# A change to a kernel

A Trainium2 kernel in raw Bass. Each change is traced through the code before it is run; then its result is given, and at the end why.

## The inputs

From the reference program:

~~~python
kernel_name = 'mk_macaron_d1_jaxref_r4_000b4e'
~~~

The reference program's inputs, by name, type and shape:

~~~text
L0_attn_x: float32 [4, 1024, 512]
L0_attn_wq: float32 [512, 512]
L0_attn_wk: float32 [512, 512]
L0_attn_wv: float32 [512, 512]
L0_attn_wo: float32 [512, 512]
L0_attn_inv_freq: float32 [16]
L0_ffn_W1: float32 [2048, 512]
L0_ffn_W2: float32 [512, 2048]
L0_ffn_W3: float32 [2048, 512]
~~~

## The kernel

This version passes the check below. Parts that the changes do not touch are left out, as marked.

~~~python
from contextlib import ExitStack
import numpy as np
import concourse.bass as bass
from concourse import mybir
FP32 = mybir.dt.float32
FP32R = mybir.dt.float32r
ALU = mybir.AluOpType
ACT = mybir.ActivationFunctionType
AX = mybir.AxisListType
B, S, D, HID = 4, 1024, 512, 2048
HEADS = 16
HD = D // HEADS
NF = HD // 2
P = 128
TOK = 512
TILES = B * S // TOK
SUBS = TOK // P
KT = D // P
HT = HID // P
POS = S // P
EPS = 1e-5
# ... lines 22 to 28 stand in the diff
    def mark(self, ins):
        ins.then_inc(self.sem, 1)
        self.k += 1
        return self.start + self.k
def wide(ap, dim, n):
    shape = list(ap.shape)
    shape[dim] = n
    return ap.broadcast_to(shape)
def build(nc, x, up_raw, w2t, attn_raw, inv_freq, hadamard, identity, out):
    ctx = ExitStack()
    with ctx:
        def sb(name, shape, dt=FP32):
            return ctx.enter_context(nc.sbuf_tensor(name, shape, dt))
        def sem(name):
            return ctx.enter_context(nc.semaphore(name))
        up_pairs = nc.dram_tensor("up_pairs", [HT, P, 2 * 2 * KT * P], FP32).ap()
        down_pairs = nc.dram_tensor("down_pairs", [HT, P, 2 * D], FP32).ap()
        w_attn = sb("w_attn", [P, 4, 2, KT, D], FP32R)
        w_up = sb("w_up", [P, 2, 2, 2, KT, P], FP32R)
        w_down = sb("w_down", [P, 2, 2, D], FP32R)
        xt = [sb(f"xt{i}", [P, 2, KT, TOK], FP32R) for i in range(2)]
        hid = sb("hid", [P, 2, 2, TOK], FP32R)
        gated = sb("gated", [P, 2, TOK])
        x_in = sb("x_in", [P, SUBS, D])
        x_mid = sb("x_mid", [P, SUBS, D])
        x_out = sb("x_out", [P, SUBS, D])
        tok = sb("tok", [P, 4 * SUBS, D])
        prod = sb("prod", [P, 2, 2 * HEADS * HD])
        scores = sb("scores", [P, HEADS, HEADS])
        head_max = sb("head_max", [P, HEADS])
        head_sum = sb("head_sum", [P, HEADS])
        cos_t = sb("cos_t", [P, TILES * SUBS, NF])
        sin_t = sb("sin_t", [P, TILES * SUBS, NF])
        ident = sb("ident", [P, P])
        hada = sb("hada", [P, P])
# ... lines 64 to 67 left out
        eps = sb("eps", [P, SUBS])
        mixed = sb("mixed", [P, HEADS, HD])
        carrier = sb("carrier", [P, 64])
        minus_half = sb("minus_half", [P, SUBS])
# ... lines 72 to 90 stand in the diff
        s_up_hi = sem("s_up_hi")
        s_up_lo = sem("s_up_lo")
        s_wattn = sem("s_wattn")
        s_up_done = sem("s_up_done")
        s_silu = sem("s_silu")
        s_h = sem("s_h")
        s_hid_hi = sem("s_hid_hi")
        s_hid_lo = sem("s_hid_lo")
        s_down_done = sem("s_down_done")
        s_added = sem("s_added")
# ... lines 101 to 103 left out
        s_ln = sem("s_ln")
        s_xt_ps = sem("s_xt_ps")
        s_xt_hi = sem("s_xt_hi")
        s_xt_lo = sem("s_xt_lo")
        s_wo = sem("s_wo")
        s_x2 = sem("s_x2")
        s_mid = sem("s_mid")
# ... lines 111 to 113 left out
        s_v = sem("s_v")
        s_shift = sem("s_shift")
        s_exp = sem("s_exp")
        s_attn = sem("s_attn")
        s_dve = sem("s_dve")
# ... lines 119 to 124 stand in the diff
        def _(sp):
            def up_slot(u):
                return w_up[:, u].rearrange("p a b c d -> p (a b c d)").bitcast(FP32)
            def down_slot(u):
# ... lines 129 to 160 stand in the diff
                sp.wait_ge(s_up_lo, j + 1)
                sp.dma_start(up_pairs[j], up_slot(u)).then_inc(s_up_stored[u], 16)
            for u in range(2):
                sp.wait_ge(s_up_stored[u], 8 * HT)
            def load_up(j, u):
                sp.dma_start(up_slot(u), slab(up_pairs, j)).then_inc(s_up_loaded[u], 16)
            def load_down(j, u):
                sp.dma_start(down_slot(u), slab(down_pairs, j)).then_inc(s_down_loaded[u], 16)
            def weights(b):
                with sp.Fori(0, HT // 2) as jj:
                    for u in range(2):
                        sp.wait_ge(s_up_done, HT * b + 2 * jj + u - 1)
# ... lines 173 to 221 stand in the diff
                            pe.wait_ge(s_up_hi, j + 1)
                            pe.wait_ge(s_up_lo, j + 1)
                        else:
                            pe.wait_ge(s_up_loaded[u], 16 * (HT // 2 * (b - 1) + jj + 1))
# ... lines 226 to 257 stand in the diff
                                   w_attn[:, m, 0, k, :], w_attn[:, m, 1, k, :], k == 0, k == KT - 1)
                return ins
            def qkv(i, X, ln, build, first):
                pe.wait_ge(s_xt_lo, 4 * (build + 1))
                for s in range(SUBS):
                    if s < 2:
                        if not first:
                            pe.wait_ge(s_x2, SUBS * (i - 1) + 2 * s + 2)
                    else:
                        pe.wait_ge(s_rope, SUBS * i + s - 1)
                    for m in (Q, K):
                        ins = project(m, gu[:, 2 * (s % 2) + m, :], X, s)
                    ins.then_inc(s_qk, 1)
                    if s == 1 and not first:
                        pe.wait_ge(s_ln, ln + 1)
                        transposes(lambda t: 12 + t, acc, range(KT))
# ... lines 274 to 286 stand in the diff
                    ins = nc.tensor.transpose(gu[:, k, s * P:(s + 1) * P], x_mid[:, s, k * P:(k + 1) * P], ident[:])
                ins.then_inc(s_xt_ps, 1)
            pe.wait_ge(s_xt_lo, 4)
            ffn(0, xt[0], False, first_block=True)
            pe.wait_ge(s_ln, 2)
            transposes(lambda s: 12 + s, acc, range(KT))
            pe.wait_ge(s_wattn, 4)
            qkv(0, xt[0], None, 1, True)
# ... lines 295 to 303 stand in the diff
                pe.wait_ge(s_xt_lo, 4 * e)
                ffn(2 * i - 1, xt[0], True, lambda: pe.wait_ge(s_attn, SUBS * i), lambda s: 2 * s)
                wo(i, e)
                pe.wait_ge(s_ln, l + 1)
                transposes(lambda s: 12 + s, acc, range(KT))
                qkv(i, xt[0], l + 1, e + 1, False)
                pe.wait_ge(s_xt_lo, 4 * (e + 3))
                pe.wait_ge(s_v, SUBS * (i + 1))
                ffn(2 * i, xt[1], not last, lambda: pe.wait_ge(s_ln, l + 3), lambda s: 12 + s)
            with pe.Fori(1, LAST) as i:
# ... lines 314 to 374 stand in the diff
                if wait:
                    act.wait_ge(s_up_done, n - 1)
                    act.wait_ge(s_up_stored[u], 16 * jj)
                nc.scalar.activation(w_up[:, u, 0].rearrange("p a b c -> p (a b c)"), prod[:, u, :], ACT.Copy).then_inc(s_up_hi, 1)
            up_high(0, 0, 0, False)
# ... lines 380 to 427 stand in the diff
            nc.gpsimd.memset(eps[:], EPS).then_inc(s_tabs, 1)
            nc.gpsimd.iota(scores[:].rearrange("p a b -> p (a b)")[:, 0:POS], pattern=[[P, POS]], base=0,
                           channel_multiplier=1, allow_small_or_imprecise_dtypes=True).then_inc(s_tabs, 1)
            pool.wait_ge(s_tabs, 3)
            def inverse_root(l):
                pool.wait_ge(s_var, l + 1)
                nc.gpsimd.tensor_tensor(rstd[:], mean_var[:, :, 1], eps[:], ALU.add).then_inc(s_eps, 1)
# ... lines 435 to 447 stand in the diff
            chain = Count(s_dve)
            def link(ins):
                dve.wait_ge(s_dve, chain.mark(ins))
            places = iter(range(1, 64))
            def small_copy():
                at = next(places)
                return nc.vector.tensor_copy(carrier[:, at:at + 1], carrier[:, 0:1])
# ... lines 455 to 493 stand in the diff
                if isinstance(slot, int):
                    return heads(tok[:, slot, :])
                return tok[:, bass.ds(slot, 1), :].rearrange("p o (h d) -> p (o h) d", h=HEADS)
            def qk_piece(s, g, half):
# ... lines 498 to 501 left out
            def pv_piece(s, g, half):
# ... lines 503 to 507 left out
            def qk_sum(g, half):
                return nc.vector.tensor_reduce(scores[:, 2 * g:2 * g + 2, :],
                                               prod[:, half, :].rearrange("p (h t d) -> p h t d", h=2, t=HEADS), AX.X, ALU.add)
            def pv_sum(s, g, half):
                return nc.vector.tensor_reduce(mixed[:, 2 * g:2 * g + 2, :],
                                               prod[:, half, :].rearrange("p (h d t) -> p h d t", h=2, d=HD), AX.X, ALU.add)
# ... lines 514 to 518 left out
            def row_sums(c):
                dve.wait_ge(s_exp, c + 1)
                dve.wait_ge(s_attn, c)
                link(nc.vector.tensor_reduce(head_sum[:], scores[:], AX.X, ALU.add))
# ... lines 523 to 567 stand in the diff
                x1, x2 = src[:, :, :, 0], src[:, :, :, 1]
                dst = tok[:, 2 * s:2 * s + 2, :].rearrange("p m (h e f) -> p (m h) e f", h=HEADS, e=2)
# ... lines 570 to 577 left out
                dve.wait_ge(s_dve, chain.start + chain.k)
                at = []
                for r, part, a, t in ((0, 0, x1, cos_t), (0, 1, x2, sin_t), (1, 0, x1, sin_t), (1, 1, x2, cos_t)):
                    ins = nc.vector.tensor_tensor(tmp(r, part), a, table(t), ALU.mult)
                    at.append(chain.mark(ins))
                dve.wait_ge(s_dve, at[1])
                nc.vector.tensor_tensor(dst[:, :, 0, :], tmp(0, 0), tmp(0, 1), ALU.subtract)
# ... lines 585 to 598 stand in the diff
            C1 = 6.28125
            C2 = float(np.float32(np.round((TWO_PI - C1) * 2.0 ** 21) / 2.0 ** 21))
            C3 = float(np.float32(TWO_PI - C1 - C2))
            LIMIT = float(np.float32(3.1415925))
            for table, quarter in ((sin_t, 0.0), (cos_t, 0.25)):
# ... lines 604 to 609 left out
                link(nc.vector.scalar_tensor_tensor(r, turns, -C3, r, ALU.mult, ALU.add))
                if quarter:
# ... lines 612 to 644 stand in the diff
            dve.wait_ge(s_trig, 2 * B)
            for s in range(SUBS):
                rope(0, s)
# ... lines 648 to 668 stand in the diff
                dve.wait_ge(s_freq_out, 16 * i)
                after_attention(i, l + 1)
                rope(i, 0)
                rope(i, 1)
                xt_low(xt[1], acc, e + 2)
                rope(i, 2)
                rope(i, 3)
                if not last:
                    dve.wait_ge(s_x, 16 * (i + 2))
                    layer_norm(x_in, normed, l + 2)
                carry(s_v, SUBS * (i + 1))
# ... lines 680 to 702 stand in the diff
        h = np.block([[h, h], [h, -h]]).astype(np.float32)
    return h
# ... lines 705 to 726 left out
~~~

## The check

Each version is built for the chip and then run in the instruction-level simulator with its race detector on. The run must end, and the outputs must be finite and agree with the reference within bounds. A version can fail by a data race, a semaphore race, a deadlock, NaN or inf, wrong values, a read of memory that it has not written, or a refusal by the build. The simulator fills memory that was never written with NaN and refuses most reads of bytes that still belong to an earlier tile. The race detector takes semaphore waits and drains, with what follows from them, as order. Queue order serves between TensorE's matmuls and transposes, except in the row-tile case below; on another engine it does not order a compute instruction's write after an earlier compute instruction's read, whatever the distance. It also counts as data races, when nothing orders them, two engines on one PSUM bank and 32-partition quadrant, reads included; two matmuls from different row tiles of one tiling mode into one bank and quadrant; and two Pool instructions in which different Q7 cores both read or both write the same 16 partitions, the cores being counted from each operand's start partition. A wait on an engine's compute instruction covers its earlier compute instructions. Most reads of SBUF or PSUM bytes last written under another tensor's name are refused, padding included.

## Change 1, to the kernel above

~~~diff
--- before.py
+++ after.py
@@ -22,7 +22,8 @@
 DOWN_SCALE = 0.5 / float(np.sqrt(HID))
 SCORE_SCALE = 1.0 / float(np.sqrt(HD))
 Q, K, V, O = range(4)
-ADDS_TILE = 4
+W2_CUTS = 4
+CUT = D // W2_CUTS
 class Count:
     def __init__(self, sem):
         self.sem, self.start, self.k = sem, 0, 0
@@ -72,19 +73,20 @@
         acc = ctx.enter_context(nc.psum_tensor("acc", [P, SUBS, TOK], FP32))
         gu = ctx.enter_context(nc.psum_tensor("gu", [P, 4, TOK], FP32))
         s_const = sem("s_const")
-        s_w2 = sem("s_w2")
+        s_w2 = [sem(f"s_w2_{c}") for c in range(W2_CUTS)]
         s_x = sem("s_x")
         s_attn_raw = [sem(f"s_attn_raw{m}") for m in range(4)]
         s_up_raw = [sem(f"s_up_raw{i}") for i in range(2)]
         s_up_loaded = [sem(f"s_up_loaded{i}") for i in range(2)]
         s_down_loaded = [sem(f"s_down_loaded{i}") for i in range(2)]
         s_up_stored = [sem(f"s_up_stored{i}") for i in range(2)]
-        s_down_stored = [sem(f"s_down_stored{i}") for i in range(2)]
+        s_down_stored = [sem(f"s_down_stored{i}") for i in range(KT)]
         s_freq_out = sem("s_freq_out")
         s_tabs = sem("s_tabs")
         s_trig = sem("s_trig")
         s_angle = sem("s_angle")
         s_fwht = sem("s_fwht")
+        s_fwht_pool = sem("s_fwht_pool")
         s_had_ps = sem("s_had_ps")
         s_down_hi = sem("s_down_hi")
         s_down_lo = sem("s_down_lo")
@@ -119,6 +121,12 @@
         s_pool = sem("s_pool")
         block = ctx.enter_context(nc.Block())
         LAST = TILES - 1
+        HALVES = (range(0, 2), range(2, 4))
+        ALL = range(SUBS)
+        def columns(subs):
+            return slice(subs[0] * P, (subs[-1] + 1) * P)
+        EVEN = ((3, 3, 2), (1, 3, 2, 2, 0))
+        DENSE = ((4, 4), (4, 4))
         x_v = x.rearrange("(i s p) d -> i p s d", p=P, s=SUBS)
         out_v = out.rearrange("(i s p) d -> i p s d", p=P, s=SUBS)
         @block.sync
@@ -129,32 +137,35 @@
                 return w_down[:, u].rearrange("p a n -> p (a n)").bitcast(FP32)
             def slab(pairs, j):
                 return pairs[bass.ds(j, 1)].rearrange("o p n -> p (o n)")
-            sp.dma_start(tok[:], w2t.rearrange("a p n -> p a n")).then_inc(s_w2, 16)
+            sp.dma_start(x_in[:], x_v[0]).then_inc(s_x, 16)
+            sp.dma_start(ident[:], identity).then_inc(s_const, 16)
+            for c in (W2_CUTS - 1, *range(W2_CUTS - 1)):
+                sp.dma_start(tok[:, :, c * CUT:(c + 1) * CUT],
+                             w2t[:, :, c * CUT:(c + 1) * CUT].rearrange("a p n -> p a n")).then_inc(s_w2[c], 16)
+                if c == 0:
+                    for j in range(2):
+                        sp.dma_start(prod[:, j, :], up_raw[j]).then_inc(s_up_raw[j], 16)
             sp.dma_start(hada[:], hadamard).then_inc(s_const, 16)
-            sp.dma_start(ident[:], identity).then_inc(s_const, 16)
             sp.dma_start(freq[:], wide(inv_freq.rearrange("(a f) -> a f", a=1), 0, P)).then_inc(s_freq_out, 16)
-            sp.dma_start(x_in[:], x_v[0]).then_inc(s_x, 16)
-            for j in range(2):
-                sp.dma_start(prod[:, j, :], up_raw[j]).then_inc(s_up_raw[j], 16)
             for a in range(HT):
                 sp.wait_ge(s_down_hi, a + 1)
                 sp.wait_ge(s_down_lo, a + 1)
-                sp.dma_start(down_pairs[a], down_slot(a % 2)).then_inc(s_down_stored[a % 2], 16)
-            for u in range(2):
-                sp.wait_ge(s_down_stored[u], 8 * HT)
+                sp.dma_start(down_pairs[a].rearrange("p (a n) -> p a n", a=2), xt[1][:, :, a % KT, :].bitcast(FP32))\
+                  .then_inc(s_down_stored[a % KT], 16)
+                if a == 1:
+                    for u in range(2):
+                        sp.wait_ge(s_down_stored[u], 16)
+                        sp.dma_start(down_slot(u), down_pairs[u]).then_inc(s_down_loaded[u], 16)
+            for u in range(KT):
+                sp.wait_ge(s_down_stored[u], 16 * HT // KT)
             for m in range(4):
                 sp.dma_start(tok[:, 4 * m:4 * m + 4, :], attn_raw[m]).then_inc(s_attn_raw[m], 16)
-            for j in range(2):
-                sp.dma_start(down_slot(j), down_pairs[j]).then_inc(s_down_loaded[j], 16)
             with sp.Fori(0, HT // 2 - 1) as jj:
                 for u in range(2):
                     sp.wait_ge(s_up_hi, 2 * jj + u + 1)
                     sp.wait_ge(s_up_lo, 2 * jj + u + 1)
                     sp.dma_start(slab(up_pairs, 2 * jj + u), up_slot(u)).then_inc(s_up_stored[u], 16)
-                    sp.dma_start(prod[:, u, :],
-                                 slab(up_raw, 2 * jj + u + 2)).then_inc(s_up_raw[u], 16)
-                    sp.wait_ge(s_down_done, 2 * jj + u + 1)
-                    sp.dma_start(down_slot(u), slab(down_pairs, 2 * jj + u + 2)).then_inc(s_down_loaded[u], 16)
+                    sp.dma_start(prod[:, u, :], slab(up_raw, 2 * jj + u + 2)).then_inc(s_up_raw[u], 16)
             for u in range(2):
                 j = HT - 2 + u
                 sp.wait_ge(s_up_hi, j + 1)
@@ -173,49 +184,35 @@
                         load_up(2 * jj + u, u)
                         sp.wait_ge(s_down_done, HT * b + 2 * jj + u - 1)
                         load_down(2 * jj + u, u)
-            sp.wait_ge(s_mid, 1)
-            sp.dma_start(x_in[:], x_v[1]).then_inc(s_x, 16)
-            def iteration(i, last):
-                weights(2 * i - 1)
-                if not last:
-                    sp.wait_ge(s_mid, i + 1)
-                    sp.dma_start(x_in[:].rearrange("p s d -> p s d"),
-                                 x_v[bass.ds(i + 1, 1)].rearrange("o p s d -> p (o s) d")).then_inc(s_x, 16)
-                weights(2 * i)
-                sp.wait_ge(s_added, SUBS * (2 * i + 1))
-                sp.dma_start(out_v[bass.ds(i - 1, 1)].rearrange("o p s d -> p (o s) d"), x_out[:]).then_inc(s_freq_out, 16)
-            with sp.Fori(1, LAST) as i:
-                iteration(i, False)
-            iteration(LAST, True)
-            weights(2 * TILES - 1)
-            sp.wait_ge(s_added, SUBS * 2 * TILES)
-            sp.dma_start(out_v[LAST], x_out[:]).then_inc(s_freq_out, 16)
-            sp.wait_ge(s_freq_out, 16 * (TILES + 1))
+            with sp.Fori(1, 2 * TILES + 1) as b:
+                weights(b)
         @block.tensor
         def _(pe):
             def products(o, w_hi, w_lo, m_hi, m_lo, first, last):
                 nc.tensor.matmul(o, w_hi, m_hi, start=first, stop=False)
                 nc.tensor.matmul(o, w_hi, m_lo, start=False, stop=False)
                 return nc.tensor.matmul(o, w_lo, m_hi, start=False, stop=last)
-            def up(n, u, X):
+            def up(n, u, X, cols):
                 for w in range(2):
                     for k in range(KT):
-                        ins = products(gu[:, 2 * u + w, :], w_up[:, u, 0, w, k, :], w_up[:, u, 1, w, k, :],
-                                       X[:, 0, k, :], X[:, 1, k, :], k == 0, k == KT - 1)
+                        ins = products(gu[:, 2 * u + w, cols], w_up[:, u, 0, w, k, :], w_up[:, u, 1, w, k, :],
+                                       X[:, 0, k, cols], X[:, 1, k, cols], k == 0, k == KT - 1)
                 ins.then_inc(s_up_done, 1)
-            def down(n, u, first, last):
+            def down(n, u, subs, first, last):
                 pe.wait_ge(s_hid_lo, n + 1)
-                for s in range(SUBS):
+                for s in subs:
                     ins = products(acc[:, s, :], hid[:, u, 0, s * P:(s + 1) * P], hid[:, u, 1, s * P:(s + 1) * P],
                                    w_down[:, u, 0, :], w_down[:, u, 1, :], first, last)
                 ins.then_inc(s_down_done, 1)
-            def transposes(src, bank, ks):
+            def transposes(src, bank, ks, subs=range(SUBS)):
                 for k in ks:
-                    for s in range(SUBS):
+                    for s in subs:
                         ins = nc.tensor.transpose(bank[:, k, s * P:(s + 1) * P], tok[:, src(s), k * P:(k + 1) * P], ident[:])
                     ins.then_inc(s_xt_ps, 1)
-            def ffn(b, X, build, before_build=None, src=None, first_block=False):
+            def ffn(b, X, build, before_build=None, src=None, first_block=False, subs=range(SUBS), build_subs=range(SUBS),
+                    added=None):
                 n0 = HT * b
+                cols = slice(subs[0] * P, (subs[-1] + 1) * P)
                 def slabs(j, jj, u, kind):
                     if kind == "up":
                         if first_block:
@@ -226,32 +223,33 @@
                     else:
                         pe.wait_ge(s_down_loaded[u], 16 * (HT // 2 * b + jj + 1))
                 slabs(0, 0, 0, "up")
-                up(n0, 0, X)
+                up(n0, 0, X, cols)
                 slabs(1, 0, 1, "up")
-                up(n0 + 1, 1, X)
+                up(n0 + 1, 1, X, cols)
                 if not first_block:
-                    pe.wait_ge(s_added, SUBS * b)
+                    pe.wait_ge(s_added, SUBS * b if added is None else added)
                 else:
+                    hadamard_products()
                     pe.wait_ge(s_down_lo, HT)
                     pe.wait_ge(s_down_hi, HT)
                 slabs(0, 0, 0, "down")
-                down(n0, 0, True, False)
+                down(n0, 0, subs, True, False)
                 with pe.Fori(1, HT // 2) as jj:
                     for u in range(2):
                         slabs(2 * jj + u, jj, u, "up")
                         pe.wait_ge(s_h, n0 + 2 * jj + u - 1)
-                        up(n0 + 2 * jj + u, u, X)
+                        up(n0 + 2 * jj + u, u, X, cols)
                         v = 1 - u
                         slabs(2 * jj + u - 1, jj - v, v, "down")
-                        down(n0 + 2 * jj + u - 1, v, False, False)
+                        down(n0 + 2 * jj + u - 1, v, subs, False, False)
                 if build:
                     before_build()
                     pe.wait_ge(s_h, n0 + HT - 1)
-                    transposes(src, gu, (0, 1))
+                    transposes(src, gu, (0, 1), build_subs)
                     pe.wait_ge(s_h, n0 + HT)
-                    transposes(src, gu, (2, 3))
+                    transposes(src, gu, (2, 3), build_subs)
                 slabs(HT - 1, HT // 2 - 1, 1, "down")
-                down(n0 + HT - 1, 1, False, True)
+                down(n0 + HT - 1, 1, subs, False, True)
             def project(m, o, X, s):
                 for k in range(KT):
                     ins = products(o, X[:, 0, k, s * P:(s + 1) * P], X[:, 1, k, s * P:(s + 1) * P],
@@ -274,13 +272,16 @@
                 for s in range(SUBS):
                     pe.wait_ge(s_rope, SUBS * i + s // 2 + 3)
                     project(V, gu[:, s, :], X, s).then_inc(s_v_ps, 1)
-            pe.wait_ge(s_const, 32)
-            pe.wait_ge(s_fwht, 1)
-            for a in range(HT):
-                if a >= 4:
-                    pe.wait_ge(s_down_hi, a - 3)
-                    pe.wait_ge(s_down_lo, a - 3)
-                nc.tensor.matmul(acc[:, a % 4, :], hada[:], tok[:, a, :], start=True, stop=True).then_inc(s_had_ps, 1)
+            def hadamard_products():
+                pe.wait_ge(s_const, 32)
+                pe.wait_ge(s_fwht, 1)
+                pe.wait_ge(s_fwht_pool, 1)
+                for a in range(HT):
+                    if a >= 4:
+                        pe.wait_ge(s_down_hi, a - 3)
+                        pe.wait_ge(s_down_lo, a - 3)
+                    nc.tensor.matmul(acc[:, a % 4, :], hada[:], tok[:, a, :], start=True, stop=True).then_inc(s_had_ps, 1)
+            pe.wait_ge(s_const, 16)
             pe.wait_ge(s_ln, 1)
             for k in range(KT):
                 for s in range(SUBS):
@@ -295,9 +296,9 @@
             pe.wait_ge(s_ln, 3)
             pe.wait_ge(s_v, SUBS)
             transposes(lambda s: 12 + s, gu, range(KT))
-            def wo(i, build):
+            def wo(i, build, subs=range(SUBS)):
                 pe.wait_ge(s_xt_lo, 4 * (build + 1))
-                for s in range(SUBS):
+                for s in subs:
                     project(O, gu[:, s, :], xt[1], s).then_inc(s_wo, 1)
             def iteration(i, last):
                 e, l = 3 + 4 * (i - 1), 3 + 3 * (i - 1)
@@ -314,61 +315,52 @@
                 iteration(i, False)
             iteration(LAST, True)
             e, l = 3 + 4 * LAST - 1, 3 + 3 * LAST - 1
-            pe.wait_ge(s_attn, SUBS * TILES)
+            pe.wait_ge(s_attn, SUBS * LAST + 2)
             pe.wait_ge(s_h, HT * (2 * TILES - 1))
-            transposes(lambda s: 2 * s, gu, range(KT))
-            wo(TILES, e)
-            pe.wait_ge(s_ln, l + 1)
-            pe.wait_ge(s_added, SUBS * (2 * TILES - 1))
-            transposes(lambda s: 12 + s, acc, range(KT))
-            pe.wait_ge(s_xt_lo, 4 * (e + 2))
-            pe.wait_ge(s_x2, SUBS * TILES)
-            ffn(2 * TILES - 1, xt[1], False)
+            transposes(lambda s: 2 * s, gu, range(KT), HALVES[0])
+            for half, subs in enumerate(HALVES):
+                wo(TILES, e + 2 * half, subs)
+                pe.wait_ge(s_ln, l + half + 1)
+                pe.wait_ge(s_added, SUBS * (2 * TILES - 1) + 2 * half)
+                transposes(lambda s: 12 + s, acc, range(KT), subs)
+                pe.wait_ge(s_xt_lo, 4 * (e + 2 * half + 2))
+                pe.wait_ge(s_x2, SUBS * LAST + 2 * (half + 1))
+                ffn(2 * TILES - 1 + half, xt[0], half == 0, lambda: pe.wait_ge(s_attn, SUBS * TILES), lambda s: 2 * s,
+                    subs=subs, build_subs=HALVES[1], added=SUBS * (2 * TILES - 1) + 2 * half)
         @block.scalar
         def _(act):
-            def silu(n, u, wait):
+            def silu(n, u, wait, cols=columns(ALL)):
                 act.wait_ge(s_up_done, n + 1)
                 if wait:
                     act.wait_ge(s_hid_lo, n - 1)
-                nc.scalar.activation(gated[:, u, :], gu[:, 2 * u, :], ACT.Silu).then_inc(s_silu, 1)
-            def hid_high(n, u, wait):
+                nc.scalar.activation(gated[:, u, cols], gu[:, 2 * u, cols], ACT.Silu).then_inc(s_silu, 1)
+            def hid_high(n, u, wait, cols=columns(ALL)):
                 act.wait_ge(s_h, n + 1)
                 if wait:
                     act.wait_ge(s_down_done, n - 1)
-                nc.scalar.activation(hid[:, u, 0, :], gated[:, u, :], ACT.Copy).then_inc(s_hid_hi, 1)
-            def xt_high(X, bank, build):
+                nc.scalar.activation(hid[:, u, 0, cols], gated[:, u, cols], ACT.Copy).then_inc(s_hid_hi, 1)
+            def xt_high(X, bank, build, cols=columns(ALL)):
                 for k in range(KT):
                     act.wait_ge(s_xt_ps, 4 * build + k + 1)
-                    nc.scalar.activation(X[:, 0, k, :], bank[:, k, :], ACT.Copy).then_inc(s_xt_hi, 1)
-            def ffn(b, attention):
-                n0 = HT * b
+                    nc.scalar.activation(X[:, 0, k, cols], bank[:, k, cols], ACT.Copy).then_inc(s_xt_hi, 1)
+            def ffn(b, attention, plan=EVEN, subs=ALL):
+                n0, cols = HT * b, columns(subs)
                 if attention is None:
                     with act.Fori(0, HT // 2) as jj:
                         for u in range(2):
-                            silu(n0 + 2 * jj + u, u, True)
-                            hid_high(n0 + 2 * jj + u, u, True)
+                            silu(n0 + 2 * jj + u, u, True, cols)
+                            hid_high(n0 + 2 * jj + u, u, True, cols)
                 else:
-                    with act.Fori(0, 2) as h:
-                        for j in range(HT // 2):
-                            silu(n0 + 8 * h + j, j % 2, True)
-                            hid_high(n0 + 8 * h + j, j % 2, True)
-                            if j == HT // 4:
+                    steps = len(plan[0]) + len(plan[1])
+                    with act.Fori(0, HT // steps) as h:
+                        for j in range(steps):
+                            silu(n0 + steps * h + j, j % 2, True, cols)
+                            hid_high(n0 + steps * h + j, j % 2, True, cols)
+                            if j == len(plan[0]):
                                 exp(attention + h)
             def exp(c):
                 act.wait_ge(s_shift, c + 1)
                 nc.scalar.activation(scores[:], scores[:], ACT.Exp, scale=SCORE_SCALE).then_inc(s_exp, 1)
-            act.wait_ge(s_angle, 1)
-            nc.scalar.activation(sin_t[:, 0:POS], sin_t[:, 0:POS], ACT.Sin).then_inc(s_trig, 1)
-            nc.scalar.activation(cos_t[:, 0:POS], cos_t[:, 0:POS], ACT.Sin).then_inc(s_trig, 1)
-            act.wait_ge(s_trig, 2)
-            for r in range(1, B):
-                nc.scalar.activation(sin_t[:, r * POS:(r + 1) * POS], sin_t[:, 0:POS], ACT.Copy).then_inc(s_trig, 1)
-                nc.scalar.activation(cos_t[:, r * POS:(r + 1) * POS], cos_t[:, 0:POS], ACT.Copy).then_inc(s_trig, 1)
-            for a in range(HT):
-                act.wait_ge(s_had_ps, a + 1)
-                if a >= 2:
-                    act.wait_ge(s_down_stored[a % 2], 16 * (a // 2))
-                nc.scalar.activation(w_down[:, a % 2, 0, :], acc[:, a % 4, :], ACT.Copy, scale=DOWN_SCALE).then_inc(s_down_hi, 1)
             xt_high(xt[0], gu, 0)
             def up_high(n, jj, u, wait):
                 act.wait_ge(s_up_raw[u], 16 * (jj + 1))
@@ -380,48 +372,83 @@
             up_high(1, 0, 1, False)
             for u in range(2):
                 silu(u, u, False)
+            for a in range(HT):
+                act.wait_ge(s_had_ps, a + 1)
+                if a >= KT:
+                    act.wait_ge(s_down_stored[a % KT], 16 * (a // KT))
+                nc.scalar.activation(xt[1][:, 0, a % KT, :], acc[:, a % 4, :], ACT.Copy, scale=DOWN_SCALE).then_inc(s_down_hi, 1)
+            for u in range(2):
                 hid_high(u, u, False)
+            act.wait_ge(s_angle, 1)
+            nc.scalar.activation(sin_t[:, 0:POS], sin_t[:, 0:POS], ACT.Sin).then_inc(s_trig, 1)
+            nc.scalar.activation(cos_t[:, 0:POS], cos_t[:, 0:POS], ACT.Sin).then_inc(s_trig, 1)
+            act.wait_ge(s_trig, 2)
+            for r in range(1, B):
+                nc.scalar.activation(sin_t[:, r * POS:(r + 1) * POS], sin_t[:, 0:POS], ACT.Copy).then_inc(s_trig, 1)
+                nc.scalar.activation(cos_t[:, r * POS:(r + 1) * POS], cos_t[:, 0:POS], ACT.Copy).then_inc(s_trig, 1)
+            for u in range(KT):
+                act.wait_ge(s_down_stored[u], 16 * HT // KT)
             with act.Fori(1, HT // 2) as jj:
                 for u in range(2):
                     up_high(2 * jj + u, jj, u, True)
                     silu(2 * jj + u, u, True)
                     hid_high(2 * jj + u, u, True)
+                    act.dma_start(w_down[:, u].rearrange("p a n -> p (a n)").bitcast(FP32),
+                                  down_pairs[bass.ds(2 * jj + u, 1)].rearrange("o p n -> p (o n)")).then_inc(s_down_loaded[u], 16)
             def move_x(i):
                 act.wait_ge(s_added, SUBS * (2 * i) if not isinstance(i, int) or i > 0 else SUBS)
                 act.wait_ge(s_ln, 3 + 3 * (i - 1) + 1 if not isinstance(i, int) or i > 0 else 2)
                 if not isinstance(i, int) or i > 0:
                     act.wait_ge(s_x2, SUBS * i)
                 nc.scalar.activation(x_mid[:], x_in[:], ACT.Copy).then_inc(s_mid, 1)
+            def load_x(i):
+                act.wait_ge(s_mid, i)
+                act.dma_start(x_in[:], x_v[i] if isinstance(i, int) else
+                              x_v[bass.ds(i, 1)].rearrange("o p s d -> p (o s) d")).then_inc(s_x, 16)
+            def store_out(i):
+                act.wait_ge(s_added, SUBS * (2 * i + 3))
+                act.dma_start(out_v[i] if isinstance(i, int) else
+                              out_v[bass.ds(i, 1)].rearrange("o p s d -> p (o s) d"), x_out[:]).then_inc(s_freq_out, 16)
             def values(i):
                 for s in range(SUBS):
                     act.wait_ge(s_v_ps, SUBS * i + s + 1)
                     nc.scalar.activation(tok[:, 8 + s, :], gu[:, s, :], ACT.Copy).then_inc(s_v, 1)
             xt_high(xt[0], acc, 1)
             move_x(0)
+            load_x(1)
             values(0)
             xt_high(xt[0], gu, 2)
-            for c in range(2):
-                exp(c)
-            def iteration(i, last):
+            def iteration(i, first, last):
                 e = 3 + 4 * (i - 1)
-                ffn(2 * i - 1, SUBS * (i - 1) + 2)
+                if first:
+                    ffn(1, 0, DENSE)
+                else:
+                    ffn(2 * i - 1, SUBS * (i - 1) + 2)
                 xt_high(xt[1], gu, e)
                 xt_high(xt[0], acc, e + 1)
                 move_x(i)
+                if not last:
+                    load_x(i + 1)
                 xt_high(xt[1], acc, e + 2)
                 values(i)
                 ffn(2 * i, SUBS * i)
                 if not last:
                     xt_high(xt[0], gu, e + 3)
-            with act.Fori(1, LAST) as i:
-                iteration(i, False)
-            iteration(LAST, True)
-            for c in (SUBS * TILES - 2, SUBS * TILES - 1):
-                exp(c)
+                store_out(i - 1)
+            iteration(1, True, False)
+            with act.Fori(2, LAST) as i:
+                iteration(i, False, False)
+            iteration(LAST, False, True)
             e = 3 + 4 * LAST - 1
-            xt_high(xt[1], gu, e)
-            xt_high(xt[1], acc, e + 1)
-            ffn(2 * TILES - 1, None)
+            for half, subs in enumerate(HALVES):
+                cols = columns(subs)
+                xt_high(xt[1], gu, e + 2 * half, cols)
+                xt_high(xt[0], acc, e + 2 * half + 1, cols)
+                ffn(2 * TILES - 1 + half, None if half else SUBS * LAST + 2, EVEN, subs)
+            for half, subs in enumerate(HALVES):
+                act.wait_ge(s_added, SUBS * (2 * TILES - 1) + 2 * (half + 1))
+                act.dma_start(out_v[LAST][:, subs[0]:subs[-1] + 1, :], x_out[:, subs[0]:subs[-1] + 1, :]).then_inc(s_freq_out, 16)
+            act.wait_ge(s_freq_out, 16 * (TILES + 2))
         @block.gpsimd
         def _(pool):
             nc.gpsimd.memset(minus_half[:], -0.5).then_inc(s_tabs, 1)
@@ -435,13 +462,30 @@
                 pool.wait_ge(s_eps, l + 1)
                 nc.gpsimd.tensor_tensor(rstd[:], rstd[:], minus_half[:], ALU.pow).then_inc(s_rstd, 1)
             inverse_root(0)
+            c = W2_CUTS - 1
+            pool.wait_ge(s_w2[c], 16)
+            sums = x_out[:].rearrange("p s n -> p (s n)")[:, 0:HT // 2 * CUT].rearrange("p (t n) -> p t n", n=CUT)
+            steps = 0
+            for st in (1, 2, 4, 8):
+                v = tok[:, :, c * CUT:(c + 1) * CUT].rearrange("p (g e t) n -> p g e t n", e=2, t=st)
+                for g in range(HT // (2 * st)):
+                    a, b = v[:, g, 0], v[:, g, 1]
+                    nc.gpsimd.tensor_tensor(sums[:, g * st:(g + 1) * st], a, b, ALU.add).then_inc(s_pool, 1)
+                    nc.gpsimd.tensor_tensor(b, a, b, ALU.subtract).then_inc(s_pool, 1)
+                    steps += 2
+                pool.wait_ge(s_pool, steps)
+                for g in range(HT // (2 * st)):
+                    nc.gpsimd.tensor_copy(v[:, g, 0], sums[:, g * st:(g + 1) * st]).then_inc(s_pool, 1)
+                    steps += 1
+                pool.wait_ge(s_pool, steps)
+            nc.gpsimd.memset(eps[:], EPS).then_inc(s_fwht_pool, 1)
             for m in range(4):
                 pool.wait_ge(s_attn_raw[m], 16)
                 raw = tok[:, 4 * m:4 * m + 4, :]
                 nc.gpsimd.tensor_copy(w_attn[:, m, 0], raw).then_inc(s_pool, 1)
-                pool.wait_ge(s_pool, m + 1)
+                pool.wait_ge(s_pool, steps + m + 1)
                 nc.gpsimd.tensor_tensor(w_attn[:, m, 1], raw, w_attn[:, m, 0].bitcast(FP32), ALU.subtract).then_inc(s_wattn, 1)
-            with pool.Fori(1, 3 + 3 * LAST) as l:
+            with pool.Fori(1, 4 + 3 * LAST) as l:
                 inverse_root(l)
         @block.vector
         def _(dve):
@@ -455,39 +499,38 @@
             def carry(sem, value):
                 dve.wait_ge(sem, value)
                 small_copy()
-            def h_and_low(n, u, wait, between, wait_dve=True):
+            def h_and_low(n, u, between, cols=columns(ALL)):
                 dve.wait_ge(s_silu, n + 1)
-                nc.vector.tensor_tensor(gated[:, u, :], gated[:, u, :], gu[:, 2 * u + 1, :], ALU.mult).then_inc(s_h, 1)
+                nc.vector.tensor_tensor(gated[:, u, cols], gated[:, u, cols], gu[:, 2 * u + 1, cols], ALU.mult).then_inc(s_h, 1)
                 between()
                 dve.wait_ge(s_hid_hi, n + 1)
-                nc.vector.tensor_tensor(hid[:, u, 1, :], gated[:, u, :], hid[:, u, 0, :].bitcast(FP32), ALU.subtract)\
+                nc.vector.tensor_tensor(hid[:, u, 1, cols], gated[:, u, cols], hid[:, u, 0, cols].bitcast(FP32), ALU.subtract)\
                     .then_inc(s_hid_lo, 1)
-            def xt_low(X, bank, build):
+            def xt_low(X, bank, build, cols=columns(ALL)):
                 for k in range(KT):
                     dve.wait_ge(s_xt_hi, 4 * build + k + 1)
-                    nc.vector.tensor_tensor(X[:, 1, k, :], bank[:, k, :], X[:, 0, k, :].bitcast(FP32), ALU.subtract)\
+                    nc.vector.tensor_tensor(X[:, 1, k, cols], bank[:, k, cols], X[:, 0, k, cols].bitcast(FP32), ALU.subtract)\
                         .then_inc(s_xt_lo, 1)
             def l_is_later(l):
                 return not isinstance(l, int) or l > 0
-            def layer_norm(src, dst, l):
-                for s in range(SUBS):
+            def layer_norm(src, dst, l, subs=ALL):
+                for s in subs:
                     at = chain.mark(nc.vector.bn_stats(stats[:, s, :], src[:, s, :]))
                 carry(s_dve, at)
                 if l_is_later(l):
                     carry(s_ln, l)
-                for s in range(SUBS):
+                for s in subs:
                     ins = nc.vector.bn_aggr(mean_var[:, s, :], stats[:, s, :])
                 ins.then_inc(s_var, 1)
                 dve.wait_ge(s_rstd, l + 1)
-                for s in range(SUBS):
+                for s in subs:
                     ins = nc.vector.tensor_scalar(dst(s), src[:, s, :], mean_var[:, s, 0:1], rstd[:, s:s + 1],
                                                   ALU.subtract, ALU.mult)
                 ins.then_inc(s_ln, 1)
-            def add_sums(b, src, dst):
+            def add_sums(b, x, subs=ALL):
                 dve.wait_ge(s_down_done, HT * (b + 1))
-                for s in range(SUBS):
-                    ins = nc.vector.tensor_tensor(dst[:, s, :], src[:, s, :], acc[:, s, :], ALU.add)
-                    ins.then_inc(s_added, 1)
+                for s in subs:
+                    nc.vector.tensor_tensor(x[:, s, :], x[:, s, :], acc[:, s, :], ALU.add).then_inc(s_added, 1)
             def heads(ap):
                 return ap.rearrange("p (h d) -> p h d", h=HEADS)
             def tok_at(slot):
@@ -523,45 +566,55 @@
                 chain.mark(nc.vector.reciprocal(head_sum[:], head_sum[:]))
             PIECES = HEADS // 2
             CHAIN_SUB = 4 * PIECES + 3
-            def attention_sub(s, c, step):
+            def attention_sub(s, c, plan, step):
                 free = [chain.start + chain.k] * 2
-                for j in range(HT // 2):
-                    g = 2 * (j % 4)
-                    at = []
-                    piece = qk_piece if j < 4 else pv_piece
-                    def first():
-                        dve.wait_ge(s_dve, free[0])
-                        at.append(chain.mark(piece(s, g, 0)))
-                    if j == HT // 4:
+                made = []
+                units = iter(range(2 * PIECES))
+                def products_of(u):
+                    half = u % 2
+                    dve.wait_ge(s_dve, free[half])
+                    piece = qk_piece if u < PIECES else pv_piece
+                    made.append((u, chain.mark(piece(s, u % PIECES, half))))
+                def sum_of_oldest():
+                    u, at = made.pop(0)
+                    half = u % 2
+                    dve.wait_ge(s_dve, at)
+                    free[half] = chain.mark(qk_sum(u, half) if u < PIECES else pv_sum(s, u % PIECES, half))
+                    return free[half]
+                for j, n in enumerate(plan[0] + plan[1]):
+                    scored = j == len(plan[0])
+                    mine = [next(units) for _ in range(n)]
+                    if scored:
                         step(j, lambda: None)
                         row_sums(c)
-                        first()
                     else:
-                        step(j, first)
-                    dve.wait_ge(s_dve, free[1])
-                    at.append(chain.mark(piece(s, g + 1, 1)))
-                    for half in range(2):
-                        dve.wait_ge(s_dve, at[half])
-                        done = free[half] = chain.mark(qk_sum(g + half, half) if j < 4 else pv_sum(s, g + half, half))
-                    if j == HT // 4 - 1:
+                        step(j, lambda: products_of(mine.pop(0)) if mine else None)
+                    if mine and (made or scored):
+                        products_of(mine.pop(0))
+                    while made:
+                        done = sum_of_oldest()
+                        if mine:
+                            products_of(mine.pop(0))
+                    if j == len(plan[0]) - 1:
                         shift(done, c)
-                    if j == HT // 2 - 1:
-                        dve.wait_ge(s_dve, done)
-                        nc.vector.tensor_tensor(tok_at(2 * s), mixed[:], wide(head_sum[:, :, None], 2, HD),
-                                                ALU.mult).then_inc(s_attn, 1)
-            def ffn(b, subs, c):
-                n0 = HT * b
-                if subs is None:
+                assert next(units, None) is None
+                dve.wait_ge(s_dve, done)
+                nc.vector.tensor_tensor(tok_at(2 * s), mixed[:], wide(head_sum[:, :, None], 2, HD), ALU.mult).then_inc(s_attn, 1)
+            def ffn(b, first_sub, c, plan=EVEN, subs=ALL):
+                n0, cols = HT * b, columns(subs)
+                if first_sub is None:
                     with dve.Fori(0, HT // 2) as jj:
                         for u in range(2):
-                            h_and_low(n0 + 2 * jj + u, u, True, lambda: None)
+                            h_and_low(n0 + 2 * jj + u, u, lambda: None, cols)
                     return
+                steps = len(plan[0]) + len(plan[1])
                 start = chain.start + chain.k
-                with dve.Fori(0, 2) as h:
+                with dve.Fori(0, HT // steps) as h:
                     chain.start, chain.k = start + CHAIN_SUB * h, 0
-                    attention_sub(h + subs, c + h, lambda j, between: h_and_low(n0 + 8 * h + j, j % 2, True, between))
+                    attention_sub(h + first_sub, c + h, plan,
+                                  lambda j, between: h_and_low(n0 + steps * h + j, j % 2, between, cols))
                     assert chain.k == CHAIN_SUB, chain.k
-                chain.start, chain.k = start + 2 * CHAIN_SUB, 0
+                chain.start, chain.k = start + HT // steps * CHAIN_SUB, 0
             def rope(i, s):
                 dve.wait_ge(s_qk, SUBS * i + s + 1)
                 src = gu[:, 2 * (s % 2):2 * (s % 2) + 2, :].rearrange("p m (h f e) -> p (m h) f e", h=HEADS, e=2)
@@ -585,14 +638,42 @@
                 dve.wait_ge(s_dve, at[3])
                 link(nc.vector.tensor_tensor(dst[:, :, 1, :], tmp(1, 0), tmp(1, 1), ALU.add))
                 small_copy().then_inc(s_rope, 1)
+            def up_low(n, u):
+                dve.wait_ge(s_up_hi, n + 1)
+                nc.vector.tensor_tensor(w_up[:, u, 1].rearrange("p a b c -> p (a b c)"), prod[:, u, :],
+                                        w_up[:, u, 0].rearrange("p a b c -> p (a b c)").bitcast(FP32), ALU.subtract).then_inc(s_up_lo, 1)
             link(nc.vector.memset(carrier[:, 0:1], 0.0))
             dve.wait_ge(s_x, 16)
             layer_norm(x_in, lambda s: x_mid[:, s, :], 0)
+            xt_low(xt[0], gu, 0)
+            for c in range(W2_CUTS - 1):
+                dve.wait_ge(s_w2[c], 16)
+                for st in (1, 2, 4, 8):
+                    v = tok[:, :, c * CUT:(c + 1) * CUT].rearrange("p (g e t) n -> p g e t n", e=2, t=st)
+                    a, b = v[:, :, 0], v[:, :, 1]
+                    link(nc.vector.tensor_tensor(b, a, b, ALU.subtract))
+                    for g in range(HT // 2 // st if st < 8 else 1) if st not in (1, 8) else (None,):
+                        if g is None:
+                            ga, gb = (a[:, :, 0], b[:, :, 0]) if st == 1 else (a[:, 0], b[:, 0])
+                        else:
+                            ga, gb = a[:, g], b[:, g]
+                        chain.mark(nc.vector.scalar_tensor_tensor(ga, ga, 2.0, gb, ALU.mult, ALU.subtract))
+                    dve.wait_ge(s_dve, chain.start + chain.k)
+            small_copy().then_inc(s_fwht, 1)
+            up_low(0, 0)
+            up_low(1, 1)
+            for a in range(HT):
+                dve.wait_ge(s_down_hi, a + 1)
+                nc.vector.scalar_tensor_tensor(xt[1][:, 1, a % KT, :], acc[:, a % 4, :], DOWN_SCALE,
+                                               xt[1][:, 0, a % KT, :].bitcast(FP32), ALU.mult, ALU.subtract).then_inc(s_down_lo, 1)
+            for u in range(2):
+                h_and_low(u, u, lambda: None)
             dve.wait_ge(s_freq_out, 16)
             dve.wait_ge(s_tabs, 3)
             pos = scores[:].rearrange("p a b -> p (a b)")[:, 0:POS]
-            angle = gated[:, 0, 0:POS * NF].rearrange("p (a b) -> p a b", a=POS)
-            turns = gated[:, 1, 0:POS * NF].rearrange("p (a b) -> p a b", a=POS)
+            spare = mixed[:].rearrange("p a b -> p (a b)")
+            angle = spare[:, 0:POS * NF].rearrange("p (a b) -> p a b", a=POS)
+            turns = spare[:, POS * NF:2 * POS * NF].rearrange("p (a b) -> p a b", a=POS)
             link(nc.vector.tensor_tensor(angle, wide(pos[:, :, None], 2, NF), wide(freq[:, None, :], 1, POS), ALU.mult))
             MAGIC = 1.5 * 2.0 ** 23
             TWO_PI = 2.0 * np.pi
@@ -612,33 +693,14 @@
                     link(nc.vector.tensor_scalar(r, r, float(np.pi / 2), None, ALU.add))
                 link(nc.vector.tensor_scalar(r, r, LIMIT, -LIMIT, ALU.min, ALU.max))
             small_copy().then_inc(s_angle, 1)
-            dve.wait_ge(s_w2, 16)
-            for st in (1, 2, 4, 8):
-                v = tok[:].rearrange("p (g e t) n -> p g e (t n)", e=2, t=st)
-                a, b = v[:, :, 0, :], v[:, :, 1, :]
-                link(nc.vector.tensor_tensor(b, a, b, ALU.subtract))
-                link(nc.vector.scalar_tensor_tensor(a, a, 2.0, b, ALU.mult, ALU.subtract))
-            small_copy().then_inc(s_fwht, 1)
-            for a in range(HT):
-                dve.wait_ge(s_down_hi, a + 1)
-                nc.vector.scalar_tensor_tensor(w_down[:, a % 2, 1, :], acc[:, a % 4, :], DOWN_SCALE,
-                                               w_down[:, a % 2, 0, :].bitcast(FP32), ALU.mult, ALU.subtract).then_inc(s_down_lo, 1)
-            xt_low(xt[0], gu, 0)
-            def up_low(n, u):
-                dve.wait_ge(s_up_hi, n + 1)
-                nc.vector.tensor_tensor(w_up[:, u, 1].rearrange("p a b c -> p (a b c)"), prod[:, u, :],
-                                        w_up[:, u, 0].rearrange("p a b c -> p (a b c)").bitcast(FP32), ALU.subtract).then_inc(s_up_lo, 1)
-            up_low(0, 0)
-            up_low(1, 1)
-            for u in range(2):
-                h_and_low(u, u, False, lambda: None)
             with dve.Fori(1, HT // 2) as jj:
                 for u in range(2):
                     up_low(2 * jj + u, u)
-                    h_and_low(2 * jj + u, u, True, lambda: None)
-            normed = lambda s: tok[:, 12 + s, :]
+                    h_and_low(2 * jj + u, u, lambda: None)
+            def normed(s):
+                return tok[:, 12 + s, :]
             dve.wait_ge(s_wattn, 4)
-            add_sums(0, x_in, x_in)
+            add_sums(0, x_in)
             dve.wait_ge(s_added, SUBS)
             layer_norm(x_in, normed, 1)
             xt_low(xt[0], acc, 1)
@@ -648,21 +710,22 @@
             dve.wait_ge(s_x, 32)
             layer_norm(x_in, normed, 2)
             xt_low(xt[0], gu, 2)
-            dve.wait_ge(s_v, SUBS)
-            for s in range(2):
-                attention_sub(s, s, lambda j, between: between())
-            def after_attention(i, l):
+            carry(s_v, SUBS)
+            def after_attention(i, l, subs=ALL):
                 dve.wait_ge(s_mid, i)
-                for s in range(SUBS):
+                for s in subs:
                     dve.wait_ge(s_wo, SUBS * (i - 1) + s + 1)
                     nc.vector.tensor_tensor(x_out[:, s, :], x_mid[:, s, :], gu[:, s, :], ALU.add).then_inc(s_x2, 1)
-                dve.wait_ge(s_x2, SUBS * i)
-                layer_norm(x_out, normed, l)
-            def iteration(i, last):
+                dve.wait_ge(s_x2, SUBS * (i - 1) + subs[-1] + 1)
+                layer_norm(x_out, normed, l, subs)
+            def iteration(i, first, last):
                 e, l = 3 + 4 * (i - 1), 3 + 3 * (i - 1)
-                ffn(2 * i - 1, 2, SUBS * (i - 1) + 2)
+                if first:
+                    ffn(1, 0, 0, DENSE)
+                else:
+                    ffn(2 * i - 1, 2, SUBS * (i - 1) + 2)
                 xt_low(xt[1], gu, e)
-                add_sums(2 * i - 1, x_in, x_in)
+                add_sums(2 * i - 1, x_in)
                 dve.wait_ge(s_added, SUBS * 2 * i)
                 layer_norm(x_in, normed, l)
                 xt_low(xt[0], acc, e + 1)
@@ -680,23 +743,26 @@
                 ffn(2 * i, 0, SUBS * i)
                 if not last:
                     xt_low(xt[0], gu, e + 3)
-                add_sums(2 * i, x_out, x_out)
+                add_sums(2 * i, x_out)
+            iteration(1, True, False)
             start = chain.start + chain.k
             PER = 3 * SUBS + 4 * CHAIN_SUB + 5 * SUBS
-            with dve.Fori(1, LAST) as i:
-                chain.start, chain.k = start + PER * (i - 1), 0
-                iteration(i, False)
-            chain.start, chain.k = start + PER * (LAST - 1), 0
-            iteration(LAST, True)
-            for s in range(2, SUBS):
-                attention_sub(s, SUBS * LAST + s, lambda j, between: between())
+            with dve.Fori(2, LAST) as i:
+                chain.start, chain.k = start + PER * (i - 2), 0
+                iteration(i, False, False)
+            chain.start, chain.k = start + PER * (LAST - 2), 0
+            iteration(LAST, False, True)
             e, l = 3 + 4 * LAST - 1, 3 + 3 * LAST - 1
-            xt_low(xt[1], gu, e)
-            dve.wait_ge(s_freq_out, 16 * TILES)
-            after_attention(TILES, l)
-            xt_low(xt[1], acc, e + 1)
-            ffn(2 * TILES - 1, None, None)
-            add_sums(2 * TILES - 1, x_out, x_out)
+            for half, subs in enumerate(HALVES):
+                cols = columns(subs)
+                xt_low(xt[1], gu, e + 2 * half, cols)
+                if half:
+                    add_sums(2 * TILES - 1, x_out, HALVES[0])
+                dve.wait_ge(s_freq_out, 16 * TILES)
+                after_attention(TILES, l + half, subs)
+                xt_low(xt[0], acc, e + 2 * half + 1, cols)
+                ffn(2 * TILES - 1 + half, None if half else 2, SUBS * LAST + 2, EVEN, subs)
+            add_sums(2 * TILES, x_out, HALVES[1])
 def hadamard_128():
     h = np.ones((1, 1), np.float32)
     while h.shape[0] < P:
~~~

### Trace

1. Hunks in order.
- Constants: `W2_CUTS = 4`, `CUT = 128`.
- Semaphores: four `s_w2`, four `s_down_stored`, new `s_fwht_pool`. Helpers: `HALVES`, `EVEN`, `DENSE`.
- Sync: reordered start loads (x, ident, w2 cut 3, cut 0, up_raw, cuts 1 and 2, hada, freq). Down pairs are staged in `xt[1]`. Stores and x loads move to the scalar queue.
- Tensor: column and subset arguments, Hadamard products placed inside the first `ffn`, `s_const` waited at 16 and later 32, a last tile in halves.
- Scalar: the Hadamard high part goes to `xt[1]`; Sin comes later; w_down slabs are loaded by `act.dma_start`; adds `load_x` and `store_out`.
- Pool: an FWHT of cut 3 through `x_out` as `sums`, then `s_fwht_pool`; one more `inverse_root`.
- Vector: three FWHT cuts, attention plans, angle scratch in `mixed`, in-place `add_sums`, halved tail.

2. w2 cuts. `tok[:, :, c*128:(c+1)*128]` is written by one DMA per semaphore `s_w2[c]`. Vector waits for cuts 0 to 2 and Pool for cut 3, each at 16. Column ranges are disjoint, so the two engines do not meet in `tok`. Closed by the separate semaphores.

3. Pool FWHT, first trip: c = 3, st = 1, g = 0. `v` has shape [P, 8, 2, 1, 128]; a is slab 0 and b is slab 1. The first instruction is `nc.gpsimd.tensor_tensor(sums[:, g * st:(g + 1) * st], a, b, ALU.add).then_inc(s_pool, 1)`, which reads a and b. The next is `nc.gpsimd.tensor_tensor(b, a, b, ALU.subtract).then_inc(s_pool, 1)`, which writes b. Is the write ordered after the first instruction's read of b? `s_pool` is incremented by the first, but the only wait is `pool.wait_ge(s_pool, steps)` after the whole g loop. Between the pair there is neither a wait nor a drain.

4. That pair under the check: queue order on an engine other than TensorE does not order a write after an earlier read, whatever the distance. The first instruction reads 128 columns of slab 1 and the second writes the same 128 columns on the same 128 partitions. The GPSIMD page of the Trainium skill likewise says that completion of a Pool instruction does not hold back the next one, and only what waits on its semaphore is gated. Middle trip, st = 4, g = 1: a is slabs 8 to 11, b is slabs 12 to 15, the same unordered pair. Last, st = 8, g = 0: b is slabs 8 to 15, the same again. There are 15 such pairs, on every schedule. This is likely a data race over `tok`.

5. The rest of the Pool part. `sums` needs 8 * 128 = 1024 of the 2048 elements of `x_out`; the copies back follow the wait. Counts per stage are 24, 12, 6 and 3, total 45; `steps + m + 1` continues from 45. The repeated `memset(eps[:], EPS)` follows `pool.wait_ge(s_eps, l + 1)`, so its earlier read is covered. The increments agree.

6. `s_const`. Ident and hada both add 16, and no sync wait stands between them. PE now does `pe.wait_ge(s_const, 16)` and reads `ident` in the x_mid transposes. Can hada's increments help to meet 16? The DMA page says completion is not FIFO per issuing engine, and that two DMAs in flight on one semaphore can fill each other's count. The `s_ln` wait that follows depends on `s_x`, not on ident. So 16 is not proof of ident: a second fault, of the semaphore kind. Its bad interleaving requires hada, issued after four w2 cuts and two up_raw loads, to finish parts early.

7. Vector FWHT. `link(... (b, a, b, ALU.subtract))` waits before a is rewritten, and the g pieces of `ga` are disjoint; `dve.wait_ge(s_dve, chain.start + chain.k)` ends each stage. For st = 2, g runs over 4 groups; for st = 4, over 2. Ordered.

8. Hadamard staging. For a = 4, ACT waits `s_down_stored[0]` at 16, then overwrites `xt[1][:, 0, 0, :]`; Vector follows `s_down_hi`. PE reuses acc bank 0 after `s_down_hi` and `s_down_lo` reach 1. For a = 15 the values are 48, 12 and 12. Each slot semaphore has one store in flight. No cycle: the first `up` products precede `hadamard_products()`, and ACT issues both silus before taking the Hadamard banks.

9. w_down loads. For n = 2, ACT passes `s_down_done` at 1 in `hid_high`, so slot 0 was consumed; `s_down_stored` at 64 on all four covers the DRAM pairs. `load_down` in `weights(1)` waits for `s_down_done` 15 before slot 0. These hold.

10. Attention plans. EVEN sums to 8 and 8 over 8 steps, two trips; DENSE to 8 and 8 over 4 steps, four trips. Chain marks per sub are 16 products, 16 sums and 3 others, which equals `CHAIN_SUB` = 35. With n = 4, unit 2 waits `free[0]`, set by the sum of unit 0. A final n = 0 keeps `done` from the step before.

11. Stores. `s_freq_out` gets freq, three `store_out` and two halves: 6 * 16 = 96 = `16 * (TILES + 2)`. Vector's 16 * i before x_out is rewritten needs store i - 2, which follows `add_sums(2 * (i - 1))`. This releases.

12. Weighing. No deadlock was found in the places traced. The Pool write of b after the unwaited read of b is unordered on every schedule, from the first pair after cut 3 lands. The shared `s_const` count is a second fault, and a semaphore race is the alternative report; hada is issued much later than cut 3, so the Pool pair should be met first. The forecast is a data race on `tok` in the Pool FWHT.

Verdict before the run: it fails with a data race (chance of passing: 5 in 100).

### Result

The version failed with a semaphore race.

~~~text
SemaphoreRace: PE (I-220) waits for semaphore $100 s_const >= 16, which can be met by SP (I-53) (incremented it to 16) and also by SP (I-60) (incremented it to 32): on hardware the wait may pass after either.
~~~

## Trying a fix

Trace step 6 found this fault: `s_const` is raised by the `ident` load (I-53, to 16) and the `hada` load (I-60, to 32), so the wait of I-220 for 16 proves neither. A semaphore for `ident` alone cures it. The Pool pair of steps 3 and 4 still lacks its wait and is mended too.

~~~diff
--- before.py
+++ after.py
@@ -74,4 +74,5 @@
         gu = ctx.enter_context(nc.psum_tensor("gu", [P, 4, TOK], FP32))
         s_const = sem("s_const")
+        s_ident = sem("s_ident")
         s_w2 = [sem(f"s_w2_{c}") for c in range(W2_CUTS)]
         s_x = sem("s_x")
@@ -139,5 +140,5 @@
                 return pairs[bass.ds(j, 1)].rearrange("o p n -> p (o n)")
             sp.dma_start(x_in[:], x_v[0]).then_inc(s_x, 16)
-            sp.dma_start(ident[:], identity).then_inc(s_const, 16)
+            sp.dma_start(ident[:], identity).then_inc(s_ident, 16)
             for c in (W2_CUTS - 1, *range(W2_CUTS - 1)):
                 sp.dma_start(tok[:, :, c * CUT:(c + 1) * CUT],
@@ -274,5 +275,5 @@
                     project(V, gu[:, s, :], X, s).then_inc(s_v_ps, 1)
             def hadamard_products():
-                pe.wait_ge(s_const, 32)
+                pe.wait_ge(s_const, 16)
                 pe.wait_ge(s_fwht, 1)
                 pe.wait_ge(s_fwht_pool, 1)
@@ -282,5 +283,5 @@
                         pe.wait_ge(s_down_lo, a - 3)
                     nc.tensor.matmul(acc[:, a % 4, :], hada[:], tok[:, a, :], start=True, stop=True).then_inc(s_had_ps, 1)
-            pe.wait_ge(s_const, 16)
+            pe.wait_ge(s_ident, 16)
             pe.wait_ge(s_ln, 1)
             for k in range(KT):
@@ -472,4 +473,5 @@
                     a, b = v[:, g, 0], v[:, g, 1]
                     nc.gpsimd.tensor_tensor(sums[:, g * st:(g + 1) * st], a, b, ALU.add).then_inc(s_pool, 1)
+                    pool.wait_ge(s_pool, steps + 1)
                     nc.gpsimd.tensor_tensor(b, a, b, ALU.subtract).then_inc(s_pool, 1)
                     steps += 2
~~~

Each of `s_ident` and `s_const` now has one load and one wait for 16, so no other increment can meet either wait. In the Pool loop the sum is increment `steps + 1`, and the difference that overwrites `b` follows that wait; the total stays 45. One semaphore more is a small cost. The main risk is a second fault, hidden until now, in the reordered start or the halved last tile; the orders traced there hold. Chance of passing: 70 in 100.

The patched version passed the check.

The run confirms that a semaphore of its own for `ident` removes the refusal; the patched version was not run on a chip. Both loads still overlap. The added `pool.wait_ge(s_pool, steps + 1)` was not tested alone, so "still lacks its wait" is not shown to be a fault: no printed message names that pair. That wait is more order than the message asked for, and it gives up overlap between the sum and the difference on Pool.

## Why change 1 failed

Where a wait counts a DMA's increment, an increment that it did not count is safe only if it is ordered after the wait or after the increments that the wait counted. The load of `hada` is ordered after neither, since no sync wait separates the two loads. In the passing kernel they shared `s_const` as well, but the one wait printed was for 32, the sum of both.

A chip can be harmed too (not run). The DMA page of the Trainium skill says that two DMAs in flight on one semaphore can fill each other's count, and reports stale partitions on trn2. The `s_ln` wait rests on x, so it does not cover `ident`, and the transposes could read it not fully landed. The six DMAs issued between the two do not rule this out, since nothing is ordered across the DMA engines.

The trace in hindsight. Step 12 ranked the fault of step 6 below the Pool pair, arguing that "hada is issued much later than cut 3". Issue distance does not settle which increments can meet a wait.

Steps 4 and 12 do not establish a data race "on every schedule" of a chip. Step 4 used half of the GPSIMD page: core k begins the next instruction once it finishes its own share. Both instructions span the same 128 partitions, so each core finishes its own reads before its own later writes. By the check's stated rule the pair is unordered, as step 4 says, but the printed run that had it reported the semaphore race, so no printed run settles whether the check refuses it.

Step 11 miscounts. `TILES = B * S // TOK` is 8, so `store_out` runs seven times: freq, seven stores and two halves make 10 * 16 = 160, which is `16 * (TILES + 2)`, not 96. Its conclusion stands.

To carry over. When a wait asks for less than the total of a semaphore that several DMAs raise, check whether an increment that it does not count can also meet it. Give the DMA that is waited for alone its own semaphore, unless the other increments are ordered after the wait or after the increments that it counts.
